# A change to a kernel

A Trainium2 kernel in Tile for eight cores. Each change is traced through the code before it is run; then its result is given, and at the end why.

## The inputs

From the reference program:

~~~python
kernel_name = 'mk_macaron_d1_jaxref_r8_a635c9'
~~~

The reference program's inputs, by name, type and shape, before any split over the cores:

~~~text
L0_attn_x: bfloat16 [4, 512, 128]
L0_attn_W_qkv: bfloat16 [128, 384]
L0_attn_b_qkv: bfloat16 [384]
L0_attn_W_proj: bfloat16 [128, 128]
L0_attn_b_proj: bfloat16 [128]
L0_ffn_Wqkv: bfloat16 [6, 128, 3072]
L0_ffn_q_scale: bfloat16 [6, 64]
L0_ffn_k_scale: bfloat16 [6, 64]
L0_ffn_Wo: bfloat16 [6, 1024, 128]
L0_ffn_ln_g: bfloat16 [6, 128]
L0_ffn_ln_b: bfloat16 [6, 128]
L0_ffn_W1: bfloat16 [6, 128, 682]
L0_ffn_b1: bfloat16 [6, 682]
L0_ffn_W2: bfloat16 [6, 341, 128]
L0_ffn_b2: bfloat16 [6, 128]
~~~

## The kernel

This version passes the check below. Parts that the changes do not touch are left out, as marked.

~~~python
import math
from contextlib import ExitStack
import ml_dtypes
import numpy as np
import concourse.bass as bass
from concourse import mybir
from concourse.libnrt import PhysicalAddress
from concourse.kernels.custom_comms.subchip_allgather import plan
F32 = mybir.dt.float32
BF16 = mybir.dt.bfloat16
ACT = mybir.ActivationFunctionType
ALU = mybir.AluOpType
DEPTH = 6
NEG = -1e30
T = 256
# ... lines 16 to 18 left out
VP, FP, TP = "o", "o", "o"
# ... lines 20 to 22 left out
def _bf(a):
    return np.ascontiguousarray(a).astype(ml_dtypes.bfloat16)
def _consts():
    p = np.arange(128)
    c = {}
    c["ident"] = np.eye(128)
    c["cmat"] = np.eye(128) - 1.0 / 128
    c["jmat"] = np.full((128, 128), 1.0 / 128)
    c["jblk"] = (p[:, None] // 32 == p[None, :] // 32).astype(float)
    slopes = np.array([2.0 ** (-0.5 * (h + 1)) for h in range(16)]) * math.sqrt(8.0)
    d0 = np.minimum(p[:, None] - p[None, :], 0)
    c["dtab"] = (slopes[None, :, None] * d0[:, None, :]).reshape(128, 16 * 128)
    kaug = np.zeros((128, 4, 256))
    qaug = np.zeros((128, 256))
    j = np.arange(256)
    tl, isb = j % 128, (j >= 128).astype(float)
    for r in range(4):
        for row, sel in ((8, isb), (10, isb), (12, 1 - isb), (14, isb)):
            qaug[32 * r + row] = -tl * sel
            qaug[32 * r + row + 1] = sel
# ... lines 43 to 48 stand in the diff
    q1 = np.arange(128)[None, :]
    qh = np.arange(32)[None, :]
    diag = np.where((pp <= q1) & (q1 <= pp + 32), 0.0, NEG)
    prev = np.where((pp < 32) & (qh <= pp), 0.0, NEG)
    c["mask"] = np.concatenate([diag, prev], axis=1)
    par = []
    for odd in range(2):
        m = np.concatenate([diag, prev if odd else np.full((128, 32), NEG)], axis=1)
# ... lines 57 to 67 left out
        par.append(np.concatenate([m, ko.reshape(128, 1024)], axis=1))
    return c, np.concatenate(par, axis=0)
def _rot():
    half = np.arange(0, 64, 2, dtype=np.float32)
    inv_freq = (1.0 / 10000.0 ** (half / 64)).astype(np.float32)
    t = np.arange(512, dtype=np.float32)
    fr = (t[:, None] * inv_freq[None, :]).astype(np.float32)
    bs = (half + 0.4 * 64) / (1.4 * 64)
    sc = bs[None, :].astype(np.float64) ** ((t - 256) / 16)[:, None]
# ... lines 77 to 79 left out
    return np.ascontiguousarray(tabs.reshape(256, 4 * T)).astype(np.float32)
class Sched:
# ... lines 82 to 84 left out
    def boost(self, eng, nm):
        b = self.SENDB if eng == "PL" and nm[0] == "h" else 0.0
        if nm[0] == "n":
            return 1000.0
        if nm[0] in "af" and nm[1].isdigit():
# ... lines 90 to 99 left out
    def op(self, eng, dur, fn, reads=(), writes=(), alloc=(), tab=None, mode="f", after=(), low=0.0, at=0.0):
        k = len(self.ops)
        deps = {}
        for nm in reads:
            d = self.last[nm]
            for q in d:
                deps[q] = max(deps.get(q, 0.0), self.lat(self.ops[q]["eng"], eng))
        for nm, lat in after:
            for q in self.last.get(nm, ()):
                deps[q] = max(deps.get(q, 0.0), lat)
        banks = set()
        for nm in list(reads) + list(writes):
            if nm in self.refs:
                banks.add(nm)
        for nm, tag in alloc:
            self.refs[nm] = dict(tag=tag, n=0, bank=None)
            banks.add(nm)
        for nm in banks:
            self.refs[nm]["n"] += 1
        self.ops.append(dict(t=at, eng=eng, dur=dur, fn=fn, deps=deps, alloc=list(alloc), banks=banks, tab=tab, mode=mode, low=low, boost=self.boost(eng, (list(writes) + [a[0] for a in alloc] + [""])[0]), nm=(list(writes) + [a[0] for a in alloc] + [""])[0]))
        for nm in writes:
            self.last[nm] = [k]
        for nm, tag in alloc:
            if nm not in writes:
                self.last[nm] = [k]
        return k
# ... lines 126 to 131 left out
    def run(self, banks):
# ... lines 133 to 143 left out
        mode, tab = "f", "L"
# ... lines 145 to 148 left out
        order = []
        while rdy:
# ... lines 151 to 185 left out
            if o["tab"] and o["tab"] != tab:
                tab = o["tab"]
# ... lines 188 to 234 left out
def _plain_consts():
# ... lines 236 to 238 left out
    mask = np.stack([np.where(kk < 32, NEG, base), base, base, base], axis=1)
# ... lines 240 to 252 left out
    return _bf(np.concatenate(mats, axis=1)), np.ascontiguousarray(f32)
def _plain(tc, nc, ins, outs):
    V, A, G, PE, D = nc.vector, nc.scalar, nc.gpsimd, nc.tensor, nc.sync
    with ExitStack() as es:
        cp = es.enter_context(tc.sbuf_pool(name="pconst", bufs=1))
# ... lines 258 to 263 left out
        ident, cmat, jmat, blk = (mats[:, i, :] for i in range(4))
        mask = tb[:, 0:640].rearrange("p (b k) -> p b k", b=4)
# ... lines 266 to 268 left out
        def mm(out, lhsT, rhs, start=True, stop=True):
            PE.matmul(out, lhsT, rhs, start=start, stop=stop, skip_group_check=True)
# ... lines 271 to 280 left out
        xb, sq, lv, rs, xn = sb("pxb", [128, 512], BF16), sb("psq", [128, 512], BF16), sb("plv", [128, 512]), sb("prs", [128, 512]), sb("pxn", [128, 512])
# ... lines 282 to 293 left out
        gl, u = sb("pgl", [128, 512], BF16), sb("pu", [128, 512], BF16)
        wag, wpj = sb("pwag", [128, 384], BF16), sb("pwpj", [128, 128], BF16)
        bq, bqf, bp, bpf = sb("pbq", [8, 48], BF16), sb("pbqf", [8, 48]), sb("pbp", [128, 1], BF16), sb("pbpf", [128, 1])
        bv, onerow = sb("pbv", [1, 128], BF16), sb("ponerow", [1, 128], BF16)
        V.memset(onerow[:], 1.0)
        bb, gs, ge, gp = sb("pbb", [128, 512]), sb("pgs", [128, 512]), sb("pge", [128, 512]), sb("pgp", [128, 512], BF16)
        gm = sb("pgm", [128, 2])
        qg, kg, vg = sb("pqg", [8, 512], BF16), sb("pkg", [8, 512], BF16), sb("pvg", [128, 4, 128], BF16)
# ... lines 302 to 316 left out
        def heads(l, hp):
# ... lines 318 to 341 left out
            for h in range(2):
                pr = slice(64 * h, 64 * h + 64)
# ... lines 344 to 371 left out
        def layer(l):
# ... lines 373 to 380 left out
            for i in range(6):
                n = (128, 128, 85)[i % 3]
                off = 341 * (i // 3) + 128 * (i % 3)
# ... lines 384 to 398 left out
            for i in range(3):
                n, off = (128, 128, 85)[i], 128 * i
# ... lines 401 to 444 left out
        D.dma_start(out=bq[:], in_=ins["L0_attn_b_qkv"][:].rearrange("(h d) -> d h", d=8))
        D.dma_start(out=bv[:], in_=ins["L0_attn_b_qkv"][256:384].rearrange("(o n) -> o n", o=1))
        D.dma_start(out=bp[:], in_=ins["L0_attn_b_proj"][:].rearrange("(n o) -> n o", o=1))
        V.tensor_copy(bqf[:], bq[:])
        V.tensor_copy(bpf[:], bp[:])
        with tc.For_i(0, 4, 1) as b:
            D.dma_start(out=xt[:], in_=ins["L0_attn_x"][bass.ds(b, 1)].rearrange("o (k p) c -> p (o k) c", p=128))
# ... lines 452 to 457 left out
            D.dma_start(out=outs[0][bass.ds(b, 1)].rearrange("o (k p) c -> p (o k) c", p=128), in_=osb[:])
def kernel(tc, ins, outs):
    nc = tc.nc
    with ExitStack() as es:
        cp = es.enter_context(tc.sbuf_pool(name="const", bufs=1))
        wk = es.enter_context(tc.sbuf_pool(name="work", bufs=2))
        ps = es.enter_context(tc.psum_pool(name="psum", bufs=1))
        unsafe = _build(tc, nc, ins, outs, cp, wk, ps)
    with tc.If(unsafe > 0):
        _plain(tc, nc, ins, outs)
def _build(tc, nc, ins, outs, cp, wk, ps):
    V, A, G, PE = nc.vector, nc.scalar, nc.gpsimd, nc.tensor
    POOL = mybir.EngineType.Pool
    B = 128
    banks = {t: [ps.tile([128, 512], F32, name=f"{t}{i}")[:] for i in range(c)] for t, c in CAP}
    bufs = dict(sq=4, lns=3, rn=4, xh=4, aa=3, bb=3, pt=4, om=4)
    for nm, c in bufs.items():
        banks["b." + nm] = [None] * c
    S = Sched()
    S.load = lambda tab: A.preload_act_table_set(LNEXP if tab == "L" else GELU)
    def mm(out, lhsT, rhs, start=True, stop=True):
        PE.matmul(out, lhsT, rhs, start=start, stop=stop, skip_group_check=True)
    def pe(cols):
        return cols * 0.00051 + 0.003
    def act(cols, psum=True, bias=False):
        return (cols + (61 if psum else 112) + 112 * bias) / 1200.0
    def stt(cols):
        return dve(cols) + 0.06
# ... lines 486 to 492 stand in the diff
        o += cst[k].shape[1]
    early, late = offs["kaug"][0], offs["dtab"][0]
    call = np.concatenate([cst[k] for k in order], axis=1)
    cdram = nc.inline_tensor(_bf(call), name="consts")
    rdram = nc.inline_tensor(_rot(), name="rot")
    pdram = nc.inline_tensor(_bf(par), name="par")
    csb = cp.tile([128, early], BF16, name="csb")
    csb2 = cp.tile([128, late - early], BF16, name="csb2")
    psb = cp.tile([128, 160], BF16, name="psb")
    rot = cp.tile([128, 4, T], F32, name="rot")
    pid = nc.sync.partition_id()
    x_in = ins["L0_attn_x"].rearrange("b (s q p) c -> b s q p c", s=2, q=2)
    xtm = cp.tile([128, 2, 128], BF16, name="xtm")
    for st in range(2):
        nc.sync.dma_start(out=xtm[:, st, :], in_=x_in[bass.ds(nc.s_assert_within(pid >> 1, 0, 3, skip_runtime_bounds_check_because="pid is below 8"), 1), st, bass.ds(pid & 1, 1)].rearrange("b q p c -> (b q p) c"))
    nc.scalar.dma_start(out=csb[:], in_=cdram[:, 0:early])
    xno = cp.tile([128, T], BF16, name="xno")
# ... lines 510 to 512 left out
    def C(k):
        off, n = offs[k]
        return csb[:, off:off + n] if off < early else csb2[:, off - early:off - early + n]
    ident, cmat, jmat, jblk = C("ident"), C("cmat"), C("jmat"), C("jblk")
    kaug = C("kaug").rearrange("p (g c) -> p g c", g=4)
    qaug = C("qaug")
    msk = [psb[:].rearrange("p (o c) -> p o c", o=1).to_broadcast([128, 2, 160]), C("mask").rearrange("p (o c) -> p o c", o=1).to_broadcast([128, 2, 160])]
# ... lines 520 to 528 left out
    for b in range(2):
        v = cp.tile([128, 16, 65], BF16, name=f"v{b}")
        G.memset(v[:, :, 64:65], 1.0)
        vt.append(v)
    wraw, wv, wo, w2, w1r = [], [], [], [], []
    def load(l):
        t = wk.tile([128, 2048], BF16, name="wraw", tag="wraw", bufs=2)
        nc.sync.dma_start(out=t[:], in_=ins["L0_ffn_Wqkv"][l][:, 0:2048])
        wraw.append(t)
        if l == 0:
            nc.sync.dma_start(out=rot[:], in_=rdram[bass.ds((pid & 1) * 128, 128), :].rearrange("p (a t) -> p a t", a=4))
        t = cp.tile([128, 1024], BF16, name=f"wv{l}")
        nc.sync.dma_start(out=t[:], in_=ins["L0_ffn_Wqkv"][l][:, 2048:3072])
        wv.append(t)
        if l == 0:
            nc.sync.dma_start(out=psb[:], in_=pdram[bass.ds((pid & 1) * 128, 128), 0:160])
# ... lines 545 to 552 stand in the diff
        nc.sync.dma_start(out=t[0:85, 2, :], in_=ins["L0_ffn_W2"][l][256:341, :])
        w2.append(t)
    rows = cp.tile([6, 3, 128], BF16, name="rows")
    for i, k in enumerate(["L0_ffn_ln_g", "L0_ffn_ln_b", "L0_ffn_b2"]):
        nc.scalar.dma_start(out=rows[:, i, :], in_=ins[k][:, :])
    srow = cp.tile([6, 2, 64], BF16, name="srow")
    nc.scalar.dma_start(out=srow[:, 0, :], in_=ins["L0_ffn_q_scale"][:, :])
    nc.scalar.dma_start(out=srow[:, 1, :], in_=ins["L0_ffn_k_scale"][:, :])
    b1all = cp.tile([6, 682], BF16, name="b1all")
    nc.scalar.dma_start(out=b1all[:], in_=ins["L0_ffn_b1"][:, :])
# ... lines 563 to 567 left out
    tabs, b1t, w1g, wqk = {}, {}, {}, {}
    MC = [(0, 128), (128, 128), (256, 85)]
    A.preload_act_table_set(LNEXP)
    t0 = banks["o"][0]
    vps = t0[:, 0:18].rearrange("p (a l) -> p a l", a=3)
    for i in range(3):
        mm(vps[:, i, :], rows[0:6, i, :], ident[0:6, 0:6])
    vec = cp.tile([128, 3, 6], F32, name="vec")
    V.tensor_copy(vec[:], vps)
    lnb = cp.tile([128, 6], BF16, name="lnb")
    V.tensor_copy(lnb[:], vps[:, 1, :])
# ... lines 579 to 582 left out
    for i in range(4):
        mm(sps[:, i, :], srep[0:6, i].rearrange("l r f -> l (r f)"), ident[0:6, 0:6])
    svec = cp.tile([128, 4, 6], F32, name="svec")
    V.tensor_scalar(svec[:], sps, 4096.0, None, ALU.mult)
    snv = cp.tile([128, 4, 6], F32, name="snv")
    V.tensor_scalar(snv[:], sps, -4096.0, None, ALU.mult)
    S.warm = lambda bank, n: mm(bank[:, 0:n], ident, csb[:, 0:n])
    rk, rv, rx, rm = {}, {}, {}, {}
    z0, zs = [], []
    for st in range(2):
        for i in range(DEPTH):
            rx[i, st] = cp.tile([128, 1], F32, name=f"rx{i}_{st}")
            rm[i, st] = cp.tile([128, 1], F32, name=f"rm{i}_{st}")
            rv[i, st] = cp.tile([32, 16 * 65], BF16, name=f"rv{i}_{st}")
            zero = [] if st else [rx[i, st], rm[i, st], rv[i, st]]
            for g in range(4):
                rk[i, st, g] = cp.tile([128, 64 + 96], BF16, name=f"rk{i}_{st}_{g}")
                zero.append(rk[i, st, g])
# ... lines 601 to 606 stand in the diff
        for s in range(2):
            def f(s=s):
                src = wraw[l][:].rearrange("k (m r s f) -> k m r s f", r=4, s=2, f=32)
                dst = wp_[:].rearrange("k z g s r f -> k (z g) s r f")
# ... lines 611 to 633 stand in the diff
        first = (call, l) == (0, 0)
        names = []
        for z in range(2):
            for kind in range(2):
                for s in range(2):
                    def f(z=z, kind=kind, s=s):
                        src = rot[:, 2 * z + kind, :].rearrange("p (a t) -> p a t", a=2)
                        sc = (svec if kind == 0 or s == 0 else snv)[:, 2 * z + s, l:l + 1]
                        (V if first else G).tensor_scalar(tb[:, kind, :, s, z, :], src, sc, None, ALU.mult)
                    nm = f"tab{call}.{l}.{z}{kind}{s}"
                    names.append(nm)
                    S.op("DVE" if first else "PL", 0.263 if first else 0.9, f, at=4.0 if first else 0.0, writes=[nm], after=[(a, 0.1) for a in after], low=40 * (l > 0 or call > 0))
        S.join(f"tab{call}.{l}", names)
    def neighbours(me, st):
        return (st == 0 or me.rank == 0), (st == 1 or me.rank == 1)
    def send_next(cc, sem, st, dsts, src):
        for arm in tc.SwitchCoreId([POOL], n=128):
            me = plan(2, 0)[arm.pa.phys]
            if neighbours(me, st)[0]:
                w = me.writes[1 - me.rank]
                pa = PhysicalAddress.from_phys(w.dst)
                dst = dsts[st if me.rank == 0 else 1]
                cc.remote_dma(dst, src, remote_sem=cc.sems[sem + (0 if me.rank == 0 and st == 0 else 1)], pid=pa.pnc, routing_id=pa.rid, dma_engine_mask=w.engines)
# ... lines 657 to 663 left out
    def swap_pair(cc, sem, dst, src):
        for arm in tc.SwitchCoreId([POOL], n=128):
            me = plan(2, 0)[arm.pa.phys]
            w = me.writes[1 - me.rank]
            pa = PhysicalAddress.from_phys(w.dst)
            cc.remote_dma(dst, src, remote_sem=cc.sems[sem], pid=pa.pnc, routing_id=pa.rid, dma_engine_mask=w.engines)
            cc.wait_inc(cc.sems[sem], 8, acquire=[dst])
# ... lines 671 to 675 left out
    def msg(cc, call, l, i, st, dsts, src, reads, key):
        S.op("PL", 0.35, lambda: send_next(cc, semof(call, l, i), st, dsts, src()), reads=reads, writes=[f"{key}.{st}"])
# ... lines 678 to 680 left out
    def newx():
        return wk.tile([128, B], F32, name="x", tag="x", bufs=8)
# ... lines 683 to 689 left out
        S.op("DVE", 0.069, lambda: V.tensor_copy(box["xs"][64:128, 0:1], h[64:128, :]), reads=[k + "xs0"], writes=[k + "xs2"], after=halo(hkey, st))
        S.join(k + "xs", [k + "xs0", k + "xs1", k + "xs2"])
        return box
    def ln(k, rd, get, n=B):
        box = {}
        S.op("PE", pe(n), lambda: mm(S(k + "y")[:, 0:n], cmat, get()), reads=rd, writes=[k + "y"], alloc=[(k + "y", TP)])
        def f1():
# ... lines 697 to 700 left out
        def f2():
# ... lines 702 to 709 left out
    def attn_layer(cc, call, l, st, xin):
# ... lines 711 to 713 left out
        W = {}
# ... lines 715 to 717 left out
            def f():
                d, sr = vt[st][:, 8 * hf:8 * hf + 8, 0:64], S(k + f"V{hf}").rearrange("p (h d) -> p h d", h=8)
                if hf:
                    A.copy(d, sr)
                else:
                    V.tensor_copy(d, sr)
            S.op("ACT" if hf else "DVE", act(512) if hf else dve(512), f, reads=[k + f"V{hf}"], writes=[k + f"v{hf}"])
        def scores(gp, h):
            ks = k + f"{gp}{h}."
            def f():
                t = [S(ks + f"S{i}")[:, 0:320].rearrange("p (g c) -> p g c", g=2) for i in range(2)]
                for i in range(2):
                    mm(t[i], ident, msk[st], True, False)
                for a in range(2):
                    g, qk = gp + a, W[gp + a, "qk"]
                    for s in range(2):
                        for hb in range(2):
                            for i in range(2):
                                pr = slice(32 * (2 * h + i), 32 * (2 * h + i) + 32)
                                if hb == 0:
                                    mm(t[i][:, a, 0:128], qk[pr, s, 1, :], qk[pr, s, 0, :], False, s == 1)
                                else:
                                    mm(t[i][:, a, 128:160], rk[l, st, g][pr, 32 * s:32 * s + 128], qk[pr, s, 0, 0:32], False, s == 1)
            S.op("PE", 2 * pe(320) + 4 * pe(160) + 0.11, f, reads=[k + f"{gp}.qk", k + f"{gp + 1}.qk"], writes=[ks + "S0", ks + "S1"],
                 alloc=[(ks + f"S{i}", "o") for i in range(2)], mode="r", after=halo(kh + f"k{gp}", st) + halo(kh + f"k{gp + 1}", st))
            for i in range(2):
                def f(i=i):
                    if i == 0:
                        W[gp, h, "pt"] = wk.tile([128, 2, 2, 160], BF16, name="pt", tag="pt", bufs=bufs["pt"])
                    A.activation(W[gp, h, "pt"][:, i].rearrange("p g c -> p (g c)"), S(ks + f"S{i}")[:, 0:320], ACT.Exp, scale=8.0)
                S.op("ACT", act(320), f, reads=[ks + f"S{i}"] + ([ks + "pt0"] if i else []), writes=[ks + f"pt{i}"], tab="L", alloc=[] if i else [(ks + "pt0", "b.pt")])
        def pvs(g):
            kg = k + f"{g}."
            gp, ga = g & 2, g & 1
            def f(g=g, kg=kg):
                ot = S(kg + "O")[:, 0:260].rearrange("p (r d) -> p r d", r=4)
                vh = rv[l, st][:].rearrange("p (h d) -> p h d", h=16)
                pt = [W[gp, r // 2, "pt"][:, r % 2, ga] for r in range(4)]
                for r in range(4):
                    mm(ot[:, r, :], pt[r][:, 0:128], vt[st][:, 4 * g + r, :], r == 0, False)
                for r in range(4):
                    mm(ot[0:32, r, :], pt[r][0:32, 128:160], vh[:, 4 * g + r, :], False, True)
            S.op("PE", 8 * pe(65) + 0.11, f, reads=[k + f"{gp}{h}.pt{i}" for h in range(2) for i in range(2)] + [k + "v"], writes=[kg + "O"], alloc=[(kg + "O", "o")], mode="c",
                 after=halo(kh + "v", st))
            def f(g=g, kg=kg):
                c0 = 16 * (12 * call + 2 * l + st) + 4 * g
                W[g, "rd"] = recips[:, c0:c0 + 4].rearrange("p (r o) -> p r o", o=1)
                V.reciprocal(W[g, "rd"], S(kg + "O")[:, 0:260].rearrange("p (r d) -> p r d", r=4)[:, :, 64:65])
            S.op("DVE", 0.09, f, reads=[kg + "O"], writes=[kg + "rd"])
            recips_of.append(kg + "rd")
            def f(g=g, kg=kg):
                ot = S(kg + "O")[:, 0:260].rearrange("p (r d) -> p r d", r=4)
                W[g, "om"] = wk.tile([128, 4, 64], BF16, name="om", tag="om", bufs=bufs["om"])
                V.tensor_tensor(W[g, "om"][:], ot[:, :, 0:64], W[g, "rd"].to_broadcast([128, 4, 64]), ALU.mult)
            S.op("DVE", dve(256), f, reads=[kg + "O", kg + "rd"], writes=[kg + "om"], alloc=[(kg + "om", "b.om")])
            def f(g=g, kg=kg):
                t = S(kg + "O")[:, 384:512].bitcast(BF16).rearrange("p (i t) -> p i t", i=2)
                for i in range(2):
                    PE.transpose(t[:, i, :], W[g, "om"][:, 2 * i:2 * i + 2, :].rearrange("p r d -> p (r d)"), ident)
            S.op("PE", 2 * pe(B), f, reads=[kg + "om", kg + "O"], writes=[kg + "T"])
            def f(g=g, kg=kg):
                W[g, "oT"] = wk.tile([128, 2, B], BF16, name="oT", tag="oT", bufs=8)
                V.tensor_copy(W[g, "oT"][:], S(kg + "O")[:, 384:512].bitcast(BF16).rearrange("p (i t) -> p i t", i=2))
            S.op("DVE", dve(256, 2), f, reads=[kg + "T", kg + "O"], writes=[kg + "oT"])
        for g in range(4):
            kg = k + f"{g}."
            def f(g=g, kg=kg):
                t = S(kg + "P").rearrange("p (s z t) -> p s z t", z=2, s=2)
                for z in range(2):
                    for s in range(2):
                        mm(t[:, s, z, :], wqk[l][:, z, g, s].rearrange("k r f -> k (r f)"), bx["xs"][:])
            S.op("PE", 4 * pe(B), f, reads=[k + "xs", f"wqk{l}"], writes=[kg + "P"], alloc=[(kg + "P", "p")])
            def f(g=g, kg=kg):
                W[g, "sq"] = wk.tile([128, 2, 2, B], BF16, name="sq", tag="sq", bufs=bufs["sq"])
                A.activation(W[g, "sq"][:].rearrange("p s z t -> p (s z t)"), S(kg + "P"), ACT.Square)
            S.op("ACT", act(512), f, reads=[kg + "P"], writes=[kg + "sq"], alloc=[(kg + "sq", "b.sq")])
            def f(g=g, kg=kg):
                for s in range(2):
                    mm(S(kg + "J")[:, 0:256], jblk, W[g, "sq"][:, s].rearrange("p z t -> p (z t)"), s == 0, s == 1)
            S.op("PE", 2 * pe(256), f, reads=[kg + "sq"], writes=[kg + "J"], alloc=[(kg + "J", "o")])
            def f(g=g, kg=kg):
                W[g, "ln"] = wk.tile([128, 256], F32, name="lns", tag="lns", bufs=bufs["lns"])
                A.activation(W[g, "ln"][:], S(kg + "J")[:, 0:256], ACT.Ln, scale=float(2.0 ** 24), bias=tinyb[:])
            S.op("ACT", act(256, True, True), f, reads=[kg + "J"], writes=[kg + "ln"], tab="L", alloc=[(kg + "ln", "b.lns")])
            def f(g=g, kg=kg):
                W[g, "rn"] = wk.tile([128, 1, 2 * B], BF16, name="rn", tag="rn", bufs=bufs["rn"])
                A.activation(W[g, "rn"][:, 0, :], W[g, "ln"][:], ACT.Exp, scale=-0.5)
            S.op("ACT", act(256, False), f, reads=[kg + "ln"], writes=[kg + "rn"], tab="L", alloc=[(kg + "rn", "b.rn")])
            def f(g=g, kg=kg):
                W[g, "xh"] = wk.tile([128, 2, 2, B], BF16, name="xh", tag="xh", bufs=bufs["xh"])
                t = S(kg + "P").rearrange("p (s c) -> p s c", s=2)
                V.scalar_tensor_tensor(W[g, "xh"][:].rearrange("p s z t -> p s (z t)"), W[g, "rn"][:].to_broadcast([128, 2, 2 * B]), 1e12 / 4096, t, ALU.min, ALU.mult)
            S.op("DVE", dve(512), f, reads=[kg + "P", kg + "rn"], writes=[kg + "xh"], alloc=[(kg + "xh", "b.xh")])
            for kind in range(2):
                def f(g=g, kind=kind):
                    W[g, kind] = wk.tile([128, 2, 2, B], BF16, name="ab"[kind] * 2, tag="ab"[kind] * 2, bufs=bufs["aa"])
                    V.tensor_tensor(W[g, kind][:], W[g, "xh"][:], tabs[call, l][:, kind, st], ALU.mult)
# ... lines 815 to 823 stand in the diff
            S.op("PL", 0.18, f, reads=[kg + "qk"], writes=[kg + "khs"])
            msg(cc, call, l, g, st, [rk[l, 0, g][:, 0:64], rk[l, 1, g][:, 0:64]], lambda g=g: W[g, "khs"][:].rearrange("p s t -> p (s t)"),
                [kg + "khs"], kh + f"k{g}")
            if g == 0:
                vproj(0)
                vproj(1)
                S.join(k + "v", [k + "v0", k + "v1"])
                msg(cc, call, l, 4, st, [rv[l, 0][0:32, :], rv[l, 1][0:32, :]], lambda: vt[st][96:128].rearrange("p h d -> p (h d)"),
# ... lines 832 to 837 left out
        def f():
            for i in range(8):
                mm(S(k + "y")[:, 0:B], wo[l][:, i, :], W[i // 2, "oT"][:, i % 2, :], i == 0, i == 7)
        S.op("PE", 8 * pe(B), f, reads=[k + f"{g}.oT" for g in range(4)], writes=[k + "y"], alloc=[(k + "y", TP)])
        xm = k + "xm"
        def f():
            xt[xm] = newx()
            V.tensor_tensor(xt[xm][:], S(k + "y")[:, 0:B], xt[xin][:], ALU.add)
        S.op("DVE", dve(B), f, reads=[k + "y", xin], writes=[xm])
        msg(cc, call, l, 5, st, [rm[l, 0][64:128, :], rm[l, 1][64:128, :]], lambda: xt[xm][64:128, B - 1:B], [xm], kh + "m")
        return xm
    def ffn_layer(cc, call, l, st, xin):
        k = f"f{call}.{l}.{st}."
        bx = shifted(k, st, xin, rm[l, st], f"h{call}.{l}.m")
        bl = ln(k, [k + "xs"], lambda: bx["xs"][:])
        W = {}
        def f():
            W["xn"] = wk.tile([128, B], BF16, name="xn", tag="xn", bufs=3)
# ... lines 856 to 878 stand in the diff
                mm(S(k + "G")[:, 384:512], w2[l][0:n, i, :], W["u"][0:n, i, :], i == 0, i == 2)
        S.op("PE", 3 * pe(B), f, reads=[k + "u", k + "G"], writes=[k + "z"])
        xo = k + "xo"
        def f():
            xt[xo] = newx()
            V.scalar_tensor_tensor(xt[xo][:], S(k + "G")[:, 384:512], vec[:, 2, l:l + 1], xt[xin][:], ALU.add, ALU.add)
        S.op("DVE", stt(B), f, reads=[k + "z", k + "G", xin], writes=[xo])
        return xo
    X = [cp.tile([128, B], F32, name=f"X{st}") for st in range(2)]
    def macaron_ffn(cc, call, Xn):
        items = []
        for l in range(DEPTH):
            for i, bufs in [(6, rx), (4, rv), (5, rm)]:
                sl = slice(0, 32) if i == 4 else slice(64, 128)
                items.append((semof(call, l, i), [bufs[l, 0][sl, :], bufs[l, 1][sl, :]]))
            for g in range(4):
                items.append((semof(call, l, g), [rk[l, 0, g][:, 0:64], rk[l, 1, g][:, 0:64]]))
        S.op("PL", 2.0, lambda: recv_all(cc, items), reads=Xn, writes=[f"recv{call}"])
        cur = []
        for st in range(2):
            k = f"n{call}.{st}."
            box = {}
            def f(st=st, box=box):
                box["xb"] = wk.tile([128, B], BF16, name="xb", tag="xb")
                V.tensor_copy(box["xb"][:], X[st][:])
            S.op("DVE", 0.135, f, reads=[Xn[st]], writes=[k + "xb"])
            bl = ln(k, [k + "xb"], lambda box=box: box["xb"][:])
            def f(k=k, bl=bl):
                xt[k + "x"] = newx()
                V.tensor_tensor(xt[k + "x"][:], S(k + "y")[:, 0:B], bl["rs"][:], ALU.mult)
            S.op("DVE", dve(B), f, reads=[k + "y", k + "rs"], writes=[k + "x"])
            cur.append(k + "x")
        for l in range(DEPTH):
            for st in range(2):
                msg(cc, call, l, 6, st, [rx[l, 0][64:128, :], rx[l, 1][64:128, :]], lambda nm=cur[st]: xt[nm][64:128, B - 1:B], [cur[st], f"recv{call}"], f"h{call}.{l}.x")
            if call == 0:
                def f(l=l):
                    if l + 1 < DEPTH:
                        load(l + 1)
                    else:
                        nc.sync.dma_start(out=wag[:], in_=ins["L0_attn_W_qkv"][:, :])
                        nc.sync.dma_start(out=wpj[:], in_=ins["L0_attn_W_proj"][:, :])
                        nc.sync.dma_start(out=bag[:], in_=ins["L0_attn_b_qkv"][:].rearrange("(o n) -> o n", o=1))
                        nc.sync.dma_start(out=bpj[:], in_=ins["L0_attn_b_proj"][:].rearrange("(o n) -> o n", o=1))
                        nc.sync.dma_start(out=csb2[:], in_=cdram[:, early:late])
                S.op("PL", 0.0, f, reads=[cur[0]], writes=[f"load{l + 1}"])
                if l + 1 < DEPTH:
                    S.last[f"wready{l + 1}"] = S.last[f"load{l + 1}"]
            mids = [attn_layer(cc, call, l, st, cur[st]) for st in range(2)]
            if call == 0 and l + 1 < DEPTH:
                S.pending = l + 1
                prep_after(l + 1)
            if call == 0 or l + 1 < DEPTH:
                nl = (call, l + 1) if l + 1 < DEPTH else (1, 0)
                mktabs(*nl, after=[f"a{call}.{l}.0.0.m0"] + ([f"a{call}.{l - 1}.1.{g}.m{i}" for g in range(4) for i in range(2)] if l else [f"a0.{DEPTH - 1}.1.{g}.m{i}" for g in range(4) for i in range(2)] if call else []))
            cur = [ffn_layer(cc, call, l, st, mids[st]) for st in range(2)]
        out = []
        for st in range(2):
            nm = f"X{call}.{st}"
            S.op("DVE", dve(B), lambda st=st, c=cur[st]: V.scalar_tensor_tensor(X[st][:], xt[c][:], 0.5, X[st][:], ALU.mult, ALU.add), reads=[cur[st], Xn[st]], writes=[nm])
# ... lines 939 to 941 left out
        n0 = len(S.ops)
        prep(l)
        d = S.last[f"load{l}"][0]
        for q in range(n0, len(S.ops)):
            if not S.ops[q]["deps"]:
                S.ops[q]["deps"][d] = 12.0
    def global_attn(cc, Xn):
        dt_, ko_, wp_, br_, kg_, qg_ = {}, {}, {}, {}, {}, {}
# ... lines 950 to 957 stand in the diff
            br_["t"] = wk.tile([1, 2, 16, 32], BF16, name="brow", bufs=1)
            G.memset(br_["t"][:], 0.0)
            G.tensor_copy(br_["t"][:, :, :, 0:8], bag[:, 0:256].rearrange("k (z h d) -> k z h d", z=2, h=16))
        S.op("PL", 4.0, f, reads=[f"a0.{DEPTH - 1}.0.1.khs", f"load{DEPTH}"], writes=["gset"])
        gb = cp.tile([128, 9], F32, name="gb")
        def f():
            bp = S("gbp")
            for z in range(2):
                for g in range(4):
                    mm(bp[:, 4 * z + g:4 * z + g + 1], br_["t"][0:1, z, 4 * g:4 * g + 4, :].rearrange("k h d -> k (h d)"), one[0:1, :])
            mm(bp[:, 8:9], bpj[0:1, :], one[0:1, :])
        S.op("PE", 0.5, f, reads=["gset"], writes=["gbp"], alloc=[("gbp", "o")])
        S.op("DVE", 0.08, lambda: V.tensor_copy(gb[:], S("gbp")[:, 0:9]), reads=["gbp"], writes=["gb"])
        xnk = cp.tile([128, T], BF16, name="xnk")
        for st in range(2):
            k = f"g{st}."
            box = {}
            def f(st=st, box=box):
                box["xb"] = wk.tile([128, B], BF16, name="xb", tag="xb")
                V.tensor_copy(box["xb"][:], X[st][:])
            S.op("DVE", 0.135, f, reads=[Xn[st]], writes=[k + "xb"])
            bl = ln(k, [k + "xb"], lambda box=box: box["xb"][:])
            S.op("DVE", dve(B), lambda st=st, k=k, bl=bl: V.tensor_tensor(xnk[:, B * st:B * st + B], S(k + "y")[:, 0:B], bl["rs"][:], ALU.mult), reads=[k + "y", k + "rs"], writes=[k + "xn"])
        S.join("xnk", ["g0.xn", "g1.xn"])
        S.op("PL", 0.4, lambda: swap_pair(cc, nsem - 2, xno[:], xnk[:]), reads=["xnk"], writes=["xsw"])
        S.op("PL", 0.0, lambda: None, after=[("xsw", 5.0)], writes=["xno"])
        xns = [xnk, xno]
        xr = ["xnk", "xno"]
        vg = cp.tile([128, 4, 16, 9], BF16, name="vg")
# ... lines 987 to 993 stand in the diff
                 reads=[xr[w], "gset"], writes=[nm], alloc=[(nm, "p")])
# ... lines 995 to 1002 stand in the diff
            nm = f"gv{kb}"
            def f1():
                mm(S(nm)[:, 0:128], xns[kb // 2][:, 128 * (kb % 2):128 * (kb % 2) + 128], wag[:, 256:384], True, False)
                mm(S(nm)[:, 0:128], onerow[:], bag[0:1, 256:384], False, True)
            S.op("PE", 2 * pe(128), f1, reads=[xr[kb // 2], "gset"], writes=[nm], alloc=[(nm, "p")])
            S.op("DVE", dve(128), lambda: V.tensor_copy(vg[:, kb, :, 0:8], S(nm)[:, 0:128].rearrange("p (h d) -> p h d", h=16)), reads=[nm], writes=[nm + "s"])
        first = [True]
        pvn = []
        for w in range(2):
            for g in range(4):
# ... lines 1013 to 1016 left out
                    vblk(2 * w)
                    vblk(2 * w + 1)
                for rp in range(2):
                    hs = (2 * rp, 2 * rp + 1)
                    nm = f"gs{w}{g}{rp}"
                    def f1(w=w, g=g, hs=hs, nm=nm):
                        t = [S(nm + f"{r}") for r in hs]
# ... lines 1024 to 1030 stand in the diff
                                    c0 = T * kb + 128 * kb
                                    mm(t[i][:, c0:c0 + 128], ident, dt_["t"][:, 4 * g + r, :], False, True)
                    S.op("PE", 2 * pe(T) + (4 * pe(128) if w == 0 else 0) + 0.11, f1, reads=[f"gp0{g}0s", f"gp1{g}{w}s"], writes=[nm + f"{r}" for r in hs],
                         alloc=[(nm + f"{r}", "o") for r in hs], mode="r")
                    for r in hs:
                        pb = {}
                        def f1(r=r, pb=pb, nm=nm):
                            pb["t"] = wk.tile([128, 2, T], BF16, name="pg", tag="sq", bufs=bufs["sq"])
                            A.activation(pb["t"][:].rearrange("p a t -> p (a t)"), S(nm + f"{r}"), ACT.Exp, scale=1.0 / math.sqrt(8.0))
                        S.op("ACT", act(512), f1, reads=[nm + f"{r}"], writes=[nm + f"{r}p"], tab="L", alloc=[(nm + f"{r}p", "b.sq")])
                        def f2(w=w, g=g, r=r, pb=pb):
                            h = 4 * g + r
                            for kb in range(2):
                                for qb in range(2):
                                    mm(S("og")[:, 144 * qb + 9 * h:144 * qb + 9 * h + 9], pb["t"][:, kb, 128 * qb:128 * qb + 128], vg[:, 2 * w + kb, h, :], first[0], w == 1 and kb == 1)
                                    first[0] = False
                        al = [("og", "o")] if not pvn else []
                        S.op("PE", 4 * 0.06, f2, reads=[nm + f"{r}p", f"gv{2 * w}s", f"gv{2 * w + 1}s"] + ([] if al else ["og"]), writes=["og"], alloc=al)
                        pvn.append(1)
        res = []
        for st in range(2):
            k = f"go{st}"
            bx = {}
            def f1(st=st, bx=bx):
                ov = S("og")[:, 144 * st:144 * st + 144].rearrange("p (h d) -> p h d", h=16)
                bx["om"] = wk.tile([128, 128], BF16, name="ogm", tag="ogm")
                rd = recips[:, 384 + 16 * st:400 + 16 * st].rearrange("p (h o) -> p h o", o=1)
                V.reciprocal(rd, ov[:, :, 8:9])
                V.tensor_tensor(bx["om"][:].rearrange("p (h d) -> p h d", h=16), ov[:, :, 0:8], rd.to_broadcast([128, 16, 8]), ALU.mult)
            S.op("DVE", 0.55, f1, reads=["og"], writes=[k + "m"])
            recips_of.append(k + "m")
            S.op("PE", pe(128), lambda k=k, bx=bx: PE.transpose(S(k + "t")[:, 0:64].bitcast(BF16), bx["om"][:], ident), reads=[k + "m"], writes=[k + "t"], alloc=[(k + "t", "p")])
            def f1(k=k, bx=bx):
                bx["oT"] = wk.tile([128, 128], BF16, name="ogT", tag="ogT")
                V.tensor_copy(bx["oT"][:], S(k + "t")[:, 0:64].bitcast(BF16))
            S.op("DVE", 0.14, f1, reads=[k + "t"], writes=[k + "T"])
            S.op("PE", pe(128), lambda k=k, bx=bx: mm(S(k + "y")[:, 0:128], wpj[:], bx["oT"][:]), reads=[k + "T"], writes=[k + "y"], alloc=[(k + "y", "p")])
            S.op("DVE", dve(128), lambda k=k, st=st: V.scalar_tensor_tensor(X[st][:], S(k + "y")[:, 0:128], gb[:, 8:9], X[st][:], ALU.add, ALU.add), reads=[k + "y", Xn[st]], writes=[f"Xg{st}"])
# ... lines 1069 to 1071 left out
    nsem = (2 if TWO_SETS else 1) * NS * DEPTH + 2
    E = mybir.EngineType
    with tc.collective(replica_groups=[list(range(8))], shared_outs=shared, sems=nsem) as cc, \
# ... lines 1075 to 1077 left out
            def f(st=st):
                PE.transpose(S(f"xt{st}")[:, 0:64].bitcast(BF16), xtm[:, st, :], ident)
            S.op("PE", 0.1, f, writes=[f"xt{st}"], alloc=[(f"xt{st}", TP)])
            S.op("DVE", 0.2, lambda st=st: V.tensor_copy(X[st][:], S(f"xt{st}")[:, 0:64].bitcast(BF16)), reads=[f"xt{st}"], writes=[f"Xi{st}"])
# ... lines 1082 to 1088 left out
        def f():
            V.tensor_scalar(bad[:], recips[:], 1e-30, None, ALU.is_ge)
            V.scalar_tensor_tensor(bad[:], recips[:], 1e30, bad[:], ALU.is_le, ALU.mult)
        S.op("DVE", 1.1, f, reads=recips_of, writes=["bad"], low=20)
        def f():
            V.tensor_reduce(bad[:, 0:1], bad[:], mybir.AxisListType.X, ALU.min)
            V.tensor_scalar(badb[:], bad[:, 0:1], 1.0, None, ALU.is_lt)
        S.op("DVE", 0.7, f, reads=["bad"], writes=["badb"], low=20)
        S.op("PE", 0.1, lambda: mm(S("badp")[:, 0:1], jmat, badb[:]), reads=["badb"], writes=["badp"], alloc=[("badp", TP)], low=20)
        S.op("DVE", 0.08, lambda: V.tensor_copy(mine[:, 256:257], S("badp")[:, 0:1]), reads=["badp"], writes=["badm"], low=20)
# ... lines 1099 to 1101 left out
            def f(st=st, bx=bx):
                bx["xb"] = wk.tile([128, B], BF16, name="xb", tag="xb")
                V.tensor_copy(bx["xb"][:], X[st][:])
            S.op("DVE", 0.135, f, reads=[Xn[st]], writes=[f"fx{st}"])
            S.op("PE", 0.1, lambda st=st, bx=bx: PE.transpose(S(f"ft{st}")[:, 0:64].bitcast(BF16), bx["xb"][:], ident), reads=[f"fx{st}"], writes=[f"ft{st}"], alloc=[(f"ft{st}", TP)])
            S.op("DVE", 0.2, lambda st=st: V.tensor_copy(mine[:, 128 * st:128 * st + 128], S(f"ft{st}")[:, 0:64].bitcast(BF16)), reads=[f"ft{st}"], writes=[f"mine{st}"])
        S.run(banks)
        cc.remote_dma_broadcast_einops(every[:], mine[:], remote_sem=cc.sems[nsem - 1], repeat="R p f -> S p R f")
# ... lines 1110 to 1120 left out
~~~

## The check

Each version is built for the chip and then run in the instruction-level simulator with its race detector on. The run must end, and the outputs must be finite and agree with the reference within bounds. A version can fail by a data race, a semaphore race, a deadlock, NaN or inf, wrong values, a read of memory that it has not written, or a refusal by the build. The simulator fills memory that was never written with NaN and refuses most reads of bytes that still belong to an earlier tile. Tile gives a tile its slot at its first write; tiles of one tag take their slots in the order in which the code first writes them, while other ready work may be reordered; a deadlock over slots is found when the kernel is built. The race detector takes semaphore waits and drains, with what follows from them, as order. Queue order serves between TensorE's matmuls and transposes, except in the row-tile case below; on another engine it does not order a compute instruction's write after an earlier compute instruction's read, whatever the distance. It also counts as data races, when nothing orders them, two engines on one PSUM bank and 32-partition quadrant, reads included; two matmuls from different row tiles of one tiling mode into one bank and quadrant; and two Pool instructions in which different Q7 cores both read or both write the same 16 partitions, the cores being counted from each operand's start partition. A wait on an engine's compute instruction covers its earlier compute instructions. Most reads of SBUF or PSUM bytes last written under another tensor's name are refused, padding included.

## Change 1, to the kernel above

~~~diff
--- before.py
+++ after.py
@@ -43,6 +43,7 @@
         for g in range(4):
             kaug[32 * r + 8, g] = slopes[4 * g + r] * (1 - isb)
             kaug[32 * r + 9, g] = slopes[4 * g + r] * (tl - 256) * (1 - isb)
+    c["pick"] = np.concatenate([np.repeat((p == 32 * k).astype(float)[:, None], 128, axis=1) for k in range(4)], axis=1)
     c["kaug"] = kaug.reshape(128, 1024)
     c["qaug"] = qaug
     pp = p[:, None]
@@ -486,7 +487,7 @@
     def dve(cols, acc=1):
         return 0.066 + cols / 960.0 / acc
     cst, par = _consts()
-    order = ["ident", "cmat", "jmat", "jblk", "mask", "kaug", "qaug", "dtab"]
+    order = ["ident", "cmat", "jmat", "jblk", "mask", "pick", "kaug", "qaug", "dtab"]
     offs, o = {}, 0
     for k in order:
         offs[k] = (o, cst[k].shape[1])
@@ -545,8 +546,10 @@
         t = cp.tile([128, 8, 128], BF16, name=f"wo{l}")
         nc.sync.dma_start(out=t[:], in_=ins["L0_ffn_Wo"][l].rearrange("(c p) n -> p c n", p=128))
         wo.append(t)
-        t = cp.tile([128, 682], BF16, name=f"w1r{l}")
-        nc.sync.dma_start(out=t[:], in_=ins["L0_ffn_W1"][l])
+        t = cp.tile([128, 768], BF16, name=f"w1r{l}")
+        for h in range(2):
+            (V if l == 0 else G).memset(t[:, 384 * h + 341:384 * h + 384], 0.0)
+            nc.sync.dma_start(out=t[:, 384 * h:384 * h + 341], in_=ins["L0_ffn_W1"][l][:, 341 - 341 * h:682 - 341 * h])
         w1r.append(t)
         t = cp.tile([128, 3, 128], BF16, name=f"w2{l}")
         nc.sync.dma_start(out=t[:, 0:2, :], in_=ins["L0_ffn_W2"][l][0:256, :].rearrange("(c p) n -> p c n", p=128))
@@ -601,6 +604,10 @@
             (zs if st else z0).extend(zero)
     for i, t in enumerate(z0 + zs):
         (V if i % 3 else G).memset(t[:].bitcast(F32) if t.dtype == BF16 else t[:], 0.0)
+    brows = [cp.tile([128, 768], BF16, name=f"brows{i}") for i in range(2)]
+    for t in brows:
+        G.memset(t[:].bitcast(F32), 0.0)
+    pick = C("pick").rearrange("p (k t) -> p k t", k=4)
     def prep(l):
         wp_ = cp.tile([128, 2, 4, 2, 4, 32], BF16, name=f"wqk{l}")
         wqk[l] = wp_
@@ -611,23 +618,19 @@
                 (V if l == 0 else G).tensor_copy(dst[:, :, s], src[:, :, :, s, :])
             S.op("PL" if l else "DVE", 1.1 if l else dve(1024, 2), f, at=0.0 if l else 1.0, writes=[f"wqk{l}.{s}"], low=40 * (l > 0))
         S.join(f"wqk{l}", [f"wqk{l}.0", f"wqk{l}.1"])
-        bt = cp.tile([128, 6], F32, name=f"b1t{l}")
-        b1t[l] = bt
         nm = f"b1p{l}"
+        p0 = 32 * (l % 4)
         def f1():
-            bp = S(nm)
-            for i in range(6):
-                off, n = MC[i % 3]
-                off += 341 * (i // 3)
-                mm(bp[0:n, i:i + 1], w1r[l][:, off:off + n], lnb[:, l:l + 1], True, False)
-                mm(bp[0:n, i:i + 1], b1all[0:6, off:off + n], ident[0:6, l:l + 1], False, True)
+            for h in range(2):
+                bp = S(nm + "gh"[h])[p0:p0 + 1, 0:341]
+                off = 341 - 341 * h
+                mm(bp, lnb[:, l:l + 1], w1r[l][:, 384 * h:384 * h + 341], True, False)
+                mm(bp, ident[0:6, l:l + 1], b1all[0:6, off:off + 341], False, True)
         def f2():
-            bp = S(nm)
-            for i in (0, 3):
-                V.tensor_copy(bt[:, i:i + 2], bp[:, i:i + 2])
-                V.tensor_copy(bt[0:85, i + 2:i + 3], bp[0:85, i + 2:i + 3])
-        S.op("PE", 0.9, f1, at=0.0 if l else 8.0, writes=[nm], alloc=[(nm, "o")], low=40 * (l > 0))
-        S.op("DVE", 0.28, f2, reads=[nm], writes=[f"b1t{l}"], low=40 * (l > 0))
+            for h in range(2):
+                V.tensor_copy(brows[l // 4][p0:p0 + 1, 384 * h:384 * h + 341], S(nm + "gh"[h])[p0:p0 + 1, 0:341])
+        S.op("PE", 0.9, f1, at=0.0 if l else 8.0, writes=[nm + "g", nm + "h"], alloc=[(nm + "g", "o"), (nm + "h", "o")], low=40 * (l > 0))
+        S.op("DVE", 0.85, f2, reads=[nm + "g", nm + "h"], writes=[f"b1t{l}"], low=40 * (l > 0))
     def mktabs(call, l, after):
         tb = wk.tile([128, 2, 2, 2, 2, B], BF16, name="tab")
         tabs[call, l] = tb
@@ -815,9 +818,8 @@
                 S.op("DVE", dve(512, 2), f, reads=[kg + "xh", f"tab{call}.{l}"], writes=[kg + f"m{kind}"], alloc=[(kg + f"m{kind}", "b." + "ab"[kind] * 2)])
             def f(g=g):
                 W[g, "qk"] = wk.tile([128, 2, 2, B], BF16, name=f"qk{st}{g}", bufs=1)
-                for s in range(2):
-                    V.tensor_tensor(W[g, "qk"][:, s], W[g, 0][:, s], W[g, 1][:, 1 - s], ALU.add)
-            S.op("DVE", 2 * dve(256, 2), f, reads=[kg + "m0", kg + "m1"], writes=[kg + "qk"])
+                V.tensor_tensor(W[g, "qk"][:], W[g, 0][:], W[g, 1][:, ::-1], ALU.add)
+            S.op("DVE", dve(512, 2), f, reads=[kg + "m0", kg + "m1"], writes=[kg + "qk"])
             def f(g=g):
                 W[g, "khs"] = wk.tile([128, 2, 32], BF16, name=f"khs{g}", bufs=2)
                 G.tensor_copy(W[g, "khs"][:], W[g, "qk"][:, :, 1, B - 32:B])
@@ -856,23 +858,19 @@
             V.scalar_tensor_tensor(W["xn"][:], S(k + "y")[:, 0:B], vec[:, 0, l:l + 1], bl["rs"][:], ALU.mult, ALU.mult)
         S.op("DVE", stt(B), f, reads=[k + "y", k + "rs"], writes=[k + "xn"])
         def f():
-            for nm, o0 in (("G", 341), ("A", 0)):
+            for nm, o0 in (("G", 0), ("A", 384)):
                 for i in range(3):
-                    off, n = MC[i]
-                    mm(S(k + nm)[0:n, B * i:B * i + B], w1r[l][:, o0 + off:o0 + off + n], W["xn"][:])
-        S.op("PE", 6 * pe(B), f, reads=[k + "xn"], writes=[k + "G", k + "A"], alloc=[(k + "G", FP), (k + "A", FP)])
+                    c0 = o0 + B * i
+                    mm(S(k + nm)[:, B * i:B * i + B], w1r[l][:, c0:c0 + B], W["xn"][:], True, False)
+                    mm(S(k + nm)[:, B * i:B * i + B], brows[l // 4][:, c0:c0 + B], pick[:, l % 4, :], False, True)
+        S.op("PE", 12 * pe(B), f, reads=[k + "xn", f"b1t{l}"], writes=[k + "G", k + "A"], alloc=[(k + "G", FP), (k + "A", FP)])
         def f():
             W["gl"] = wk.tile([128, 3, B], BF16, name="gl", tag="gl")
             W["u"] = wk.tile([128, 3, B], BF16, name="u", tag="u")
-            for i in range(3):
-                n = MC[i][1]
-                A.activation(W["gl"][0:n, i, :], S(k + "G")[0:n, B * i:B * i + B], ACT.Gelu, bias=b1t[l][0:n, 3 + i:4 + i])
-        S.op("ACT", 3 * act(B, True, True), f, reads=[k + "G", f"b1t{l}"], writes=[k + "gl"], tab="G")
-        def f():
-            for i in range(3):
-                n = MC[i][1]
-                V.scalar_tensor_tensor(W["u"][0:n, i, :], S(k + "A")[0:n, B * i:B * i + B], b1t[l][0:n, i:i + 1], W["gl"][0:n, i, :], ALU.add, ALU.mult)
-        S.op("DVE", 3 * stt(B), f, reads=[k + "A", k + "gl"], writes=[k + "u"])
+            A.activation(W["gl"][:].rearrange("p i t -> p (i t)"), S(k + "G")[:, 0:384], ACT.Gelu)
+        S.op("ACT", act(384), f, reads=[k + "G"], writes=[k + "gl"], tab="G")
+        S.op("DVE", dve(384), lambda: V.tensor_tensor(W["u"][:].rearrange("p i t -> p (i t)"), S(k + "A")[:, 0:384], W["gl"][:].rearrange("p i t -> p (i t)"), ALU.mult),
+             reads=[k + "A", k + "gl"], writes=[k + "u"])
         def f():
             for i in range(3):
                 n = MC[i][1]
@@ -950,8 +948,9 @@
         def f():
             dt_["t"] = wk.tile([128, 16, 128], BF16, name="dtab", tag="wraw")
             nc.sync.dma_start(out=dt_["t"][:], in_=cdram[:, late:o].rearrange("p (h c) -> p h c", h=16))
-            ko_["t"] = wk.tile([128, 4, 256], BF16, name="kaugo", bufs=1)
-            nc.sync.dma_start(out=ko_["t"][:], in_=pdram[bass.ds((pid & 1) * 128, 128), 160:1184].rearrange("p (g c) -> p g c", g=4))
+            for g in range(4):
+                ko_[g] = wk.tile([128, 256], BF16, name="kaugo", tag=f"qk1{g}", bufs=1)
+                nc.sync.dma_start(out=ko_[g][:], in_=pdram[bass.ds((pid & 1) * 128, 128), 160 + 256 * g:416 + 256 * g])
             wp_["t"] = wk.tile([128, 2, 16, 32], BF16, name="wpad", bufs=1)
             G.memset(wp_["t"][:], 0.0)
             G.tensor_copy(wp_["t"][:, :, :, 0:8], wag[:, 0:256].rearrange("k (z h d) -> k z h d", z=2, h=16))
@@ -987,7 +986,8 @@
         G.memset(vg[:, :, :, 8:9], 1.0)
         def f():
             kg_["t"] = wk.tile([128, 4, 2, T], BF16, name="kg", tag="wraw")
-            qg_["t"] = wk.tile([128, 4, T], BF16, name="qg", bufs=1)
+            for g in range(4):
+                qg_[g] = wk.tile([128, T], BF16, name="qg", tag=f"qk0{g}", bufs=1)
         def proj(z, g, w):
             nm = f"gp{z}{g}{w}"
             S.op("PE", pe(T), lambda: mm(S(nm)[:, 0:T], wp_["t"][:, z, 4 * g:4 * g + 4, :].rearrange("k h d -> k (h d)"), xns[w][:]),
@@ -995,8 +995,8 @@
             def f1():
                 if not kg_:
                     f()
-                dst = qg_["t"][:, g, :] if z == 0 else kg_["t"][:, g, w, :]
-                aug = qaug if z == 0 else (kaug[:, g, :] if w == 0 else ko_["t"][:, g, :])
+                dst = qg_[g][:] if z == 0 else kg_["t"][:, g, w, :]
+                aug = qaug if z == 0 else (kaug[:, g, :] if w == 0 else ko_[g][:])
                 V.scalar_tensor_tensor(dst, S(nm)[:, 0:T], gb[:, 4 * z + g:4 * z + g + 1], aug, ALU.add, ALU.add)
             S.op("DVE", dve(T), f1, reads=[nm, "gb"], writes=[nm + "s"])
         def vblk(kb):
@@ -1024,7 +1024,7 @@
                         for kb in range(2):
                             for i, r in enumerate(hs):
                                 pr = slice(32 * r, 32 * r + 32)
-                                mm(t[i][:, T * kb:T * kb + T], kg_["t"][pr, g, w, 128 * kb:128 * kb + 128], qg_["t"][pr, g, :], kb == 0, w == 1)
+                                mm(t[i][:, T * kb:T * kb + T], kg_["t"][pr, g, w, 128 * kb:128 * kb + 128], qg_[g][pr, :], kb == 0, w == 1)
                         if w == 0:
                             for i, r in enumerate(hs):
                                 for kb in range(2):
~~~

### Trace

1. The hunks in order.
 - `_consts`: new `pick`, 128x512; block k has ones in row 32k only.
 - `order`: `pick` goes before `kaug`, so `early` grows by 512 columns (1024 bytes in `csb`).
 - `load`: `w1r` becomes 768 wide, gate half at 0, value half at 384; columns 341:384 and 725:768 are memset.
 - New `brows`, two [128,768] BF16 tiles, zeroed on Pool; `pick` view.
 - `prep`: the bias becomes a row at partition p0 = 32*(l%4), in two "o" banks, copied to `brows[l // 4]`.
 - `attn_layer`: two qk adds become one, with `W[g, 1][:, ::-1]`.
 - `ffn_layer`: bias by a second matmul; Gelu and the product over all 128 partitions x 384.
 - `global_attn`: `kaugo` becomes four tiles of tags `qk1{g}`, `qg` four of tags `qk0{g}`, each bufs=1; readers follow.

2. Does `pick` select the right row? `brows[l // 4][:, c0:c0 + B]` is stationary, K=128, and the moving operand is `pick[:, l % 4, :]`. For l=0 row 0, for l=3 row 96 of `brows[0]`, for l=5 row 32 of `brows[1]`. The result at (f, t) is that row's entry c0+f for every t. Rows holding other layers meet zeros, and the memset made unused rows finite. `C("pick")` lies in `csb`, because `kaug` still starts `early`. The selection is exact.

3. Are `w1r` halves consistent? h=0 loads source 341:682 to 0:341, h=1 loads 0:341 to 384:725. Old G began at 341 and old A at 0; new G begins at 0 and A at 384. For i=2, c0 is 256 or 640, reaching 384 or 768: 85 real columns and 43 zeroed ones. The memset starts at byte 682, a multiple of 2. `b1all` uses off 341 and 0, the same mapping. Every byte read has a writer under this tile's name.

4. The prep matmuls. Output is `S(nm + "gh"[h])[p0:p0 + 1, 0:341]`, one partition starting at 0, 32, 64 or 96, 1364 bytes, within one bank. The stationary operand is [128,1], then [6,1], both with partition start 0. The Trainium skill's PSUM page says `first_mm` clears a bank by written quadrants and that later writes add where bits are set; each half has its own bank, so the second matmul adds to the first. DVE then copies from partition p0 to partition p0. Layer 1's write of row 32 can meet layer 0's PE reads of all rows of `brows[0]`; these are accesses of one tile, whose dependencies Tile records, so they are ordered. Both bank names occur in `alloc`, the PE op and the DVE op, so both are counted for release. Rounding the bias to BF16 costs about 2^-9 of it, which is small.

5. FFN. For each i, a start matmul is followed by an accumulating one before the next start, so clearing the bank's bits loses no open sum. Partitions 85..127 at i=2 hold 0, Gelu(0) is 0, and u there is 0. `b1t[l]` has no remaining printed reader; the op name `b1t{l}` is still written and now read by the matmul op. The z matmul into G[:, 384:512] still depends on `u`, which follows the Gelu. This hunk closes.

6. qk add. m0 and m1 are [128,2,2,128]; the reversed operand starts at element 256 and steps -256 over s, giving m0[s]+m1[1-s]. That is the old sum. Two tensor inputs from SBUF and an SBUF output are legal on VectorE. Whether the builder takes a negative slice step is not settled by a printed line; the values are right if it does.

7. Tags of `qg_`. Writers of tag `qk0{g}`: `name=f"qk{st}{g}", bufs=1` in `attn_layer` for st=0, then `qg_[g]`. The latter's first write is in its own projection on DVE, which needs `xnk`, hence the final X of call 0, hence all call 0 qk tiles. Call 1 qk tiles come after Xg, which follows the scores that read `qg_`. The order is old qk, `qg_`, new qk, with each release reachable. This one holds.

8. Tags of `ko_`. The question is whether the write of `ko_[g]` can come before layer 5's st=1 qk. The op is `S.op("PL", 4.0, f, reads=[f"a0.{DEPTH - 1}.0.1.khs", f"load{DEPTH}"], writes=["gset"])`. It waits for layer 5, stream 0, head group 1. Nothing in it names any `a0.5.1.*` op. `load6` reads only `cur[0]` of layer 5. So after `a0.5.0.1.khs` the set-up is ready on Pool.

9. By hand for g=3 of stream 1. Tag `qk13` has one slot, taken by layers 0 to 4 in turn. Layer 5's `a0.5.1.3.qk` needs that stream's xh, m0 and m1 for group 3: about 0.6 + 0.33 + 0.33 + 0.33 us of DVE per group, with eight groups over both streams. Stream 0's group 1 is among the early ones, whereas stream 1's group 3 is the last in code order. Pool's own load here is 0.18 + 0.35 us per group plus 0.35 us for each of a stream's other messages and low-priority table work, so it has gaps for `gset`. The selection lines of `run` are left out, so the exact instant is not shown; the dependency allows the early emission and the cost figures favour it.

10. Consequence of that order. The DMA into `ko_[3]` is written after layer 4's qk and takes the slot of `qk13` once layer 4's readers end. Layer 5's qk for stream 1, group 3 then waits for `ko_[3]` to be released. Its last reader is `proj(1, 3, 1)`, through `aug = ... ko_[g][:]`, which reads `xno`. That comes from `swap_pair` of `xnk`, which needs X of both streams, which needs layer 5's attention of stream 1, which needs that qk. This is a cycle. Tiles of one tag are first written in code order, so other reordering cannot exchange them. Before the change `kaugo` had a slot of its own, so early emission was harmless.

11. Could the default tag differ from the name, so that no sharing arises? The explicit tags spell exactly the qk names and `bufs=1` matches, so sharing is the evident meaning. Space moves little: about 5 KiB added by `pick`, `brows` and `w1r`, 4 KiB saved.

12. Weighing: the bias path and the FFN close on values and order. The `ko_` sharing lets a prefetch take a slot still wanted by layer 5, with a release lying behind that layer. It rests on the schedule emitting `gset` before the last stream 1 qk, which is likely. The negative step is a minor build risk. The forecast is a slot deadlock found at build.

Verdict before the run: it deadlocks (chance of passing: 30 in 100).

### Result

The version deadlocked.

~~~text
concourse.bass_interp.DeadlockException: Deadlock detected!
Tile qk10_19887 (needed by I-19888, InstTensorTensor from kernel.py::821) is waiting for a slot of tag 'qk10' (without tag= or offset=, a tile's tag is its name) of pool 'work' (bufs=1); all of that tag's slots are held by kaugo_19101.
If the tiles on a line above must be live at the same time, raise bufs= for their tag or give some of them another tag.
Core 0, ins I-19892, InstTensorTensor from kernel.py::821 deadlocked waiting for instruction I-19888, InstTensorTensor from kernel.py::821 to start in instruction I-19892
Core 0, ins I-19896, InstTensorCopy from kernel.py::825 deadlocked waiting for instruction I-19888, InstTensorTensor from kernel.py::821 to complete in instruction I-19896
Core 0, ins I-19902, BassTileSwitchBlock from kernel.py::653 deadlocked waiting for instruction I-19896, InstTensorCopy from kernel.py::825 to complete in instruction I-19902
Core 0, ins I-19972, InstMatmult from kernel.py::480 deadlocked waiting for instruction I-19888, InstTensorTensor from kernel.py::821 to complete in instruction I-19972
Core 0, ins I-19973, InstMatmult from kernel.py::480 deadlocked waiting for instruction I-19888, InstTensorTensor from kernel.py::821 to complete in instruction I-19973
Core 0, ins I-19973, InstMatmult from kernel.py::480 deadlocked waiting for instruction I-19972, InstMatmult from kernel.py::480 to start in instruction I-19973
Core 0, ins I-19974, InstMatmult from kernel.py::480 deadlocked waiting for instruction I-19972, InstMatmult from kernel.py::480 to start in instruction I-19974
Core 0, ins I-19975, InstMatmult from kernels/tile_own_60a1526125
~~~

## Trying a fix

Steps 8 and 10 found this. The message shows it already at `qk10`: `kaugo_19101` holds the one slot, so `qk10_19887` and its add I-19888 (line 821) cannot start. The copy I-19896 and the matmuls I-19972 and I-19973 wait behind that add.

~~~diff
--- before.py
+++ after.py
@@ -949,7 +949,4 @@
             dt_["t"] = wk.tile([128, 16, 128], BF16, name="dtab", tag="wraw")
             nc.sync.dma_start(out=dt_["t"][:], in_=cdram[:, late:o].rearrange("p (h c) -> p h c", h=16))
-            for g in range(4):
-                ko_[g] = wk.tile([128, 256], BF16, name="kaugo", tag=f"qk1{g}", bufs=1)
-                nc.sync.dma_start(out=ko_[g][:], in_=pdram[bass.ds((pid & 1) * 128, 128), 160 + 256 * g:416 + 256 * g])
             wp_["t"] = wk.tile([128, 2, 16, 32], BF16, name="wpad", bufs=1)
             G.memset(wp_["t"][:], 0.0)
@@ -959,4 +956,9 @@
             G.tensor_copy(br_["t"][:, :, :, 0:8], bag[:, 0:256].rearrange("k (z h d) -> k z h d", z=2, h=16))
         S.op("PL", 4.0, f, reads=[f"a0.{DEPTH - 1}.0.1.khs", f"load{DEPTH}"], writes=["gset"])
+        def f():
+            for g in range(4):
+                ko_[g] = wk.tile([128, 256], BF16, name="kaugo", tag=f"qk1{g}", bufs=1)
+                nc.sync.dma_start(out=ko_[g][:], in_=pdram[bass.ds((pid & 1) * 128, 128), 160 + 256 * g:416 + 256 * g])
+        S.op("PL", 0.0, f, reads=[f"a0.{DEPTH - 1}.1.xm"] + [f"a0.{DEPTH - 1}.1.{g}.khs" for g in range(4)], writes=["gko"])
         gb = cp.tile([128, 9], F32, name="gb")
         def f():
@@ -999,5 +1001,5 @@
                 aug = qaug if z == 0 else (kaug[:, g, :] if w == 0 else ko_[g][:])
                 V.scalar_tensor_tensor(dst, S(nm)[:, 0:T], gb[:, 4 * z + g:4 * z + g + 1], aug, ALU.add, ALU.add)
-            S.op("DVE", dve(T), f1, reads=[nm, "gb"], writes=[nm + "s"])
+            S.op("DVE", dve(T), f1, reads=[nm, "gb", "gko"], writes=[nm + "s"])
         def vblk(kb):
             nm = f"gv{kb}"
~~~

`xm` of layer 5, stream 1 follows all its scores, and the four `khs` names cover the Pool readers, so every old `qk1{g}` tile and its readers precede `kaugo`. The projections read `gko`, and call 1 follows them, so the order is acyclic. The shared slots and the space total stay. Remaining risks are left-out rules in `run` or `boost`, and a fault in the bias rows that the deadlock hid. A pass is likely. Chance of passing: 80 in 100.

The patched version passed the check.

The patched version passed, in the check alone and not on a chip. That confirms the order of the `ko_` loads; the forecast's worry over left-out rules in `run` and `boost` caused no failure. The patch cures the fault and keeps the shared slots. It gives up the early `kaugo` load. Waiting for `xm` and giving `gko` to the `w == 0` and `z == 0` projections is slightly more schedule order than needed.

## Why change 1 failed

The deciding rule is Tile's: tiles of one tag share its `bufs` slots and are first written in code order, so with `bufs=1` the later tile waits for every reader of the earlier one. The message confirms the shared slot. The blocked tile is one of call 0, since call 1's qk tiles follow every reader of `ko_`; the message names no layer. Before change 1, `kaugo` had its own tag, so its early load took no slot from stream 1.

On a chip. The build stops while the instructions are being ordered, so no program exists and nothing reaches a chip.

The trace in hindsight. The forecast was right. Steps 8 to 10 decided it: the `gset` reads, the shared tag and the release behind `xno`.

Step 9's costs recount as 0.599 for `dve(512)` and 0.333 for each `dve(512, 2)`; step 11's growth is 1024 + 3072 + 1032 = 5128 bytes against 4096 saved on `kaugo` and `qg`.

Step 9 rested on the left-out lines of `run` and traced `qk13`; the message names `qk10`, so `kaugo` came even before stream 1's group 0. Whether `qk13` was also blocked is not shown.

The result settles step 11's doubt over the shared tag. The patched version keeps the `::-1` operand of step 6 and the `qk0{g}` sharing of step 7. Its pass closes step 6's doubt over the build, and step 7's order met no slot deadlock.

To carry over. When a prefetched tile is moved onto the tag of a per-layer tile with `bufs=1`, check that none of its readers depends on a tile of the tag that is first written after it. Where its readers need every per-layer tile of call 0, as here, its first write must come in code order after the first write of the last of them.
